# Latent cross-attention, differential self-attention and FP4-quantised feed-forward on Trainium

A Trainium2 kernel in Tile, and a series of changes to it. Each change is traced through the code, then its result is given.

The kernel updates 1024 latent rows, held as eight SBUF tiles `cm.x`, in stages: latent projections in `_latents`, cross-attention over 16 batches, self-attention over eight tiles, and a feed-forward block with FP4-rounded weights. Each large product uses operands split into a high and a low F32R part, so one product is three matmul terms accumulated in one PSUM tile. PE multiplies, ACT makes high parts and evacuates PSUM, the vector engine and GpSimd make low parts and normalise, and DMAs from the sync queue bring in weights and context. Buffers are tagged tiles: `slots` tags `s0` to `s11` have one buffer each, PSUM has three `mm`, two `sim` and one `av` buffer, and the `work` pools reuse tags across stages. The framework derives semaphore waits from the order in which the code reads and writes each tile, and `during`/`then` place side work at numbered steps of the latent stage.

## The inputs

The reference program's inputs, by name, type and shape:

~~~text
x: float32 [16, 64, 512]
ctx_1024: float32 [16, 512, 512]
mask_BxS2_bf1: bool [16, 512]
L0_xattn_g_x: float32 [512]
L0_xattn_b_x: float32 [512]
L0_xattn_g_l: float32 [512]
L0_xattn_b_l: float32 [512]
L0_xattn_w_q: float32 [512, 512]
L0_xattn_w_kv: float32 [512, 1024]
L0_xattn_w_out: float32 [512, 512]
L0_xattn_g_o: float32 [512]
L0_xattn_b_o: float32 [512]
L0_attn_Wq: float32 [512, 512]
L0_attn_Wk: float32 [512, 512]
L0_attn_Wv: float32 [512, 512]
L0_attn_Wo: float32 [512, 512]
L0_attn_lambda_q1: float32 [32]
L0_attn_lambda_k1: float32 [32]
L0_attn_lambda_q2: float32 [32]
L0_attn_lambda_k2: float32 [32]
L0_attn_ln_w: float32 [64]
L0_attn_ln_b: float32 [64]
L0_ffn_w_gate: float32 [1408, 512]
L0_ffn_w_up: float32 [1408, 512]
L0_ffn_w_down: float32 [512, 1408]
~~~

## The kernel

This version passes the check below. Parts that the changes do not touch are left out, as marked.

~~~python
import math
from contextlib import ExitStack
import concourse.bass as bass
import concourse.tile as tile
from concourse import mybir
from concourse.masks import make_identity
from concourse._compat import with_exitstack
F32 = mybir.dt.float32
F32R = mybir.dt.float32r
U32 = mybir.dt.uint32
U8 = mybir.dt.uint8
AF = mybir.ActivationFunctionType
ALU = mybir.AluOpType
AX = mybir.AxisListType
PSUM = bass.MemoryType.PSUM
DRAM = bass.MemoryType.DRAM
P = 128
D = 512
KC = D // P
B = 16
S = 64
N = 512
NJ = N // P
NT = B * S // P
FF = 1408
BLK = 16
CHUNKS = [(at, min(D, FF - at)) for at in range(0, FF, D)]
MASKED = 3.0e38
BIG = 3.4e38
LN_EPS = 1e-5
RMS_EPS = 1e-8
HEAD_DIM = 32
LAMBDA_INIT = 0.8 - 0.6 * math.exp(-0.3 * 12)
MAGIC = 1.5 * 2.0**22
SHADE = 2.0**-21
def f32(t):
    return t.bitcast(F32)
class Common:
    def __init__(self, ctx, tc):
        nc = tc.nc
        self.tc, self.nc = tc, nc
        const = ctx.enter_context(tc.tile_pool(name="const", bufs=1))
        self.const = const
        self.ident = const.tile([P, P], F32, tag="ident", name="ident")
        make_identity(nc, self.ident)
        self.mhalf = const.tile([P, 8], F32, tag="mhalf", name="mhalf")
        nc.gpsimd.memset(self.mhalf, -0.5)
        self.mmagic = const.tile([P, 1], F32, tag="mmagic", name="mmagic")
        nc.gpsimd.memset(self.mmagic, -MAGIC)
        self.masked = const.tile([P, 1], F32, tag="masked", name="masked")
        nc.gpsimd.memset(self.masked, -MASKED)
        self.rsw, self.rsT = (const.tile([P, 32], F32, tag=n, name=n) for n in ("rsw", "rsT"))
        nc.gpsimd.memset(self.rsw, 0.0)
        self.x_mv = const.tile([P, NT, 3], F32, tag="x_mv", name="x_mv")
        self.x = [const.tile([P, D], F32, tag=f"x{t}", name=f"x{t}") for t in range(NT)]
        self.small = ctx.enter_context(tc.tile_pool(name="small", bufs=4))
        self.slots = ctx.enter_context(tc.tile_pool(name="slots", bufs=1))
        self.ps_mm = ctx.enter_context(tc.tile_pool(name="ps_mm", bufs=3, space=PSUM))
        self.ps_sim = ctx.enter_context(tc.tile_pool(name="ps_sim", bufs=2, space=PSUM))
        self.ps_av = ctx.enter_context(tc.tile_pool(name="ps_av", bufs=1, space=PSUM))
    def in_order(self):
        last = {}
        for ins in self.nc.cur_bb.bb.instructions:
            if ins.engine in last:
                self.tc.add_manual_dep(
# ... lines 66 to 71 left out
    def slot(self, n, name, dt=F32R, shape=(P, KC, D)):
        return self.slots.tile(list(shape), dt, tag=f"s{n}", name=name)
    def mm(self, name):
        return self.ps_mm.tile([P, D], F32, tag="mm", name=name)
    def tr(self, name):
        return self.ps_mm.tile([P, D], F32, tag="mm", name=name)
    def two(self, name):
        return self.ps_sim.tile([P, 2, D], F32, tag="sim", name=name)
    def product(self, *args, **kwargs):
        for _ in self.terms(*args, **kwargs):
            pass
    def terms(self, ps, parts, ks, start=True, stop=True):
        terms = [(0, 2), (0, 3), (1, 2)]
        n, last = 0, len(terms) * len(ks) - 1
        for i, j in terms:
# ... lines 87 to 92 left out
            yield
    def split(self, hi, lo, src, by=None):
        self.nc.scalar.copy(hi, src)
        (by or self.nc.vector).tensor_tensor(lo, src, f32(hi), ALU.subtract)
    def rstd(self, var, n, eps, scale, name):
        nc = self.nc
        r = self.small.tile([P, n], F32, tag=f"rstd{n}", name=f"rstd_{name}")
        nc.gpsimd.tensor_scalar(r, var, scale, eps, ALU.mult, ALU.add)
        nc.gpsimd.tensor_tensor(r, r, self.mhalf[:, :n], ALU.pow)
        return r
    def moments(self, src, name, out=None):
        nc = self.nc
        st = self.small.tile([P, 6], F32, tag="st", name=f"st_{name}")
        mv = out if out is not None else self.small.tile([P, 2], F32, tag="mv", name=f"mv_{name}")
        nc.vector.bn_stats(st, src)
        nc.vector.bn_aggr(mv, st)
        r = mv[:, 1:2]
        nc.gpsimd.tensor_scalar(r, r, 1.0, LN_EPS, ALU.mult, ALU.add)
        nc.gpsimd.tensor_tensor(r, r, self.mhalf[:, :1], ALU.pow)
        return mv
    def normalize(self, dst, src, name, mv=None):
        mv = self.moments(src, name) if mv is None else mv
        self.nc.vector.tensor_scalar(dst, src, mv[:, 0:1], mv[:, 1:2], ALU.subtract, ALU.mult)
# ... lines 116 to 120 left out
    def shifted(self, dst, src, mv):
        self.nc.scalar.activation(dst, src, AF.Identity, bias=mv[:, 2:3], scale=mv[:, 1:2])
    def transpose_chunks(self, pt, src, n):
        for c in range(n):
            self.nc.tensor.transpose(
                pt[:, c * P : (c + 1) * P], src[:, c * P : (c + 1) * P], self.ident
            )
# ... lines 128 to 130 left out
    def fp4_steps(self, pool, w, n, name, first=None, second=None, tag="q_e"):
# ... lines 132 to 134 left out
        def blocks(t):
            return t.rearrange("p (n b) -> p n b", b=BLK)
        def spread(t):
            return t.unsqueeze(2).to_broadcast([P, nb, BLK])
        m = self.small.tile([P, nb], F32, tag="q_m", name=f"qm_{name}")
        s = self.small.tile([P, nb], F32, tag="q_s", name=f"qs_{name}")
        e = pool.tile([P, n], F32, tag=tag, name=f"qe_{name}")
# ... lines 142 to 158 left out
GB = 4
GT = GB // 2
class Scratch:
    def __init__(self, ctx, tc):
        pool = ctx.enter_context(tc.tile_pool(name="scratch", bufs=1, space=DRAM))
        def dram(name, shape):
            return pool.tile(shape, F32, tag=name, name=name)
# ... lines 166 to 175 left out
class Quantise:
    EVERY = 4
# ... lines 178 to 189 left out
    def home(self, w1, w2):
        self.w1, self.w2 = w1, w2
    def tick(self, new=True):
        if new and self.jobs and self.clock % self.EVERY == 0:
            self.active.append(self.piece(*self.jobs.pop()))
        self.clock += 1
        self.active = [job for job in self.active if next(job, None)]
    def finish(self, all=False):
        while self.active or (all and self.jobs):
            self.tick(all)
    def piece(self, which, c, k, src):
        cm, nc = self.cm, self.cm.nc
        name, n = f"{which}_{c}_{k}", src.shape[1]
        w = self.w2.tile([P, D], F32, tag="tri", bufs=3, name=f"qw_{name}")[:, :n]
# ... lines 204 to 207 left out
        hl = self.w1.tile([P, 2, D], F32R, tag="q_hl", name=f"qhl_{name}")[:, :, :n]
# ... lines 209 to 216 left out
class Context:
# ... lines 218 to 221 left out
    def load(self, b):
        if b < B:
            self.nat[b] = self.cm.slot(11, f"nat_{b}", F32)
            self.cm.nc.sync.dma_start(self.nat[b], self.i["ctx"][b].rearrange("(j p) d -> p j d", p=P))
            self.mv[b] = self.cm.small.tile([P, NJ, 2], F32, tag="cmv", name=f"cmv_{b}")
    def stats(self, b, j):
        if b < B:
            nc = self.cm.nc
            st = self.cm.small.tile([P, 6], F32, tag="st", name=f"cst_{b}_{j}")
            nc.vector.bn_stats(st, self.nat[b][:, j, :])
            nc.vector.bn_aggr(self.mv[b][:, j, :], st)
    def spread(self, b):
# ... lines 234 to 237 left out
        rs = self.rs[b] = cm.small.tile([P, NJ], F32, tag="rs", name=f"rs_{b}")
# ... lines 239 to 248 left out
    def every(self, b):
        if b < B:
            self.row[b] = self.cm.slots.tile([P, N], F32, tag="row", bufs=2, name=f"row_{b}")
            self.cm.nc.sync.dma_start(self.row[b], self.sc.rs[b].to_broadcast([P, N]))
    def fetch(self, b, c):
        if b < B:
            if self.raw is None:
                self.raw = self.cm.slot(10, "raw", F32)
            self.cm.nc.sync.dma_start(self.raw[:, c, :], self.i["ctxT"][b][c * P : (c + 1) * P, :])
    def high(self, b, c):
        if b < B:
            if c == 0:
                self.done[b] = tuple(
                    self.cm.slot(6 + 2 * (b % 2) + h, f"x{h}_{b}") for h in range(2)
                )
            self.cm.nc.scalar.copy(self.done[b][0][:, c, :], self.raw[:, c, :])
    def low(self, b, c):
        if b < B:
            hi, lo = (t[:, c, :] for t in self.done[b])
            by = (self.cm.nc.vector, self.cm.nc.gpsimd)[c % 2]
            by.tensor_tensor(lo, self.raw[:, c, :], f32(hi), ALU.subtract)
class CrossWeights:
    NAMES = ("g_l", "b_l", "b_x", "g_x")
    def __init__(self, cm, i):
        self.cm, self.i = cm, i
        self.vec = cm.const.tile([P, len(self.NAMES) * KC], F32, tag="vec", name="vec")
# ... lines 275 to 277 left out
        self.bq, self.bv = (cm.const.tile([P, KC], F32, tag=n, name=n) for n in ("bq", "bv"))
    def load(self, pool):
        self.rows = pool.tile([len(self.NAMES) * KC, P], F32, tag="vec", name="vec_rows")
        for n, name in enumerate(self.NAMES):
            self.cm.nc.sync.dma_start(
                self.rows[n * KC : (n + 1) * KC, :], self.i[name].rearrange("(c p) -> c p", p=P)
            )
    def turn(self):
        cm, nc = self.cm, self.cm.nc
        n = len(self.NAMES) * KC
        pt = cm.tr("vec_t")[:, :n]
        nc.tensor.transpose(pt, self.rows, cm.ident[:n, :n])
        nc.scalar.copy(self.vec, pt)
        nc.gpsimd.tensor_tensor(self.bl, self.bl, self.bx, ALU.subtract)
class SelfConstants:
    def __init__(self, cm, i):
        self.cm, self.i = cm, i
        nc, const = cm.nc, cm.const
        self.cos = const.tile([P, HEAD_DIM], F32, tag="cos", name="cos")
        self.sin = const.tile([P, HEAD_DIM], F32, tag="sin", name="sin")
        self.neglam = const.tile([P, 1], F32, tag="neglam", name="neglam")
        self.lnwb = const.tile([P, 2], F32, tag="lnwb", name="lnwb")
    def load(self):
        cm, nc, i = self.cm, self.cm.nc, self.i
        nc.sync.dma_start(self.cos, i["cos"])
        nc.sync.dma_start(self.sin, i["sin"])
        self.lv = cm.const.tile([P, 4, HEAD_DIM], F32, tag="lv", name="lv")
        for n, name in enumerate(("lq1", "lq2", "lk1", "lk2")):
            nc.sync.dma_start(self.lv[:, n, :], i[name].partition_broadcast(P))
    def work(self):
        cm, nc, lv = self.cm, self.cm.nc, self.lv
        nc.vector.tensor_tensor(lv[:, :2, :], lv[:, :2, :], lv[:, 2:, :], ALU.mult)
        dots = cm.const.tile([P, 2], F32, tag="dots", name="dots")
# ... lines 311 to 314 left out
    def load_norm(self, pool):
        self.rows = pool.tile([2, P], F32, tag="lnwb", name="lnwb_rows")
# ... lines 317 to 322 left out
    def turn_norm(self):
        cm, nc = self.cm, self.cm.nc
        pt = cm.ps_av.tile([P, D], F32, tag="av", name="lnwb_t")[:, :2]
        nc.tensor.transpose(pt, self.rows, cm.ident[:2, :2])
        nc.vector.tensor_scalar(self.lnwb, pt, 1.0 - LAMBDA_INIT, None, ALU.mult)
def latents(tc, cm, sc, i, cw, cx, sa):
    with ExitStack() as ctx:
        _latents(ctx, tc, cm, sc, i, cw, cx, sa)
def _latents(ctx, tc, cm, sc, i, cw, cx, sa):
    nc = tc.nc
    pool = ctx.enter_context(tc.tile_pool(name="l_1", bufs=1, reuse_waits="tile"))
    groups = [range(g * GT, (g + 1) * GT) for g in range(NT // GT)]
    ones = pool.tile([P, P], F32, tag="ones", name="ones")
    nc.gpsimd.memset(ones, 1.0 / D)
    w_q = cm.slot(4, "wqh"), cm.slot(5, "wql")
    w_k = tuple(pool.tile([P, KC, D], F32R, tag=f"wk{h}", name=f"wk{h}") for h in "hl")
    w_v = cm.slot(8, "wvh"), cm.slot(9, "wvl")
    cw.w_k = cm.slot(0, "xkh"), cm.slot(1, "xkl")
    cw.w_v = cm.slot(2, "xvh"), cm.slot(3, "xvl")
    source = {"q": i["w_q"], "k": i["w_kv"][:, :D], "v": i["w_kv"][:, D:]}
    raws, lns, rows, zs, mvs, sums = {}, {}, {}, {}, {}, {}
    def load(*tiles):
        for p in tiles:
            nc.sync.dma_start(cm.x[p], i["x"][p * P : (p + 1) * P, :])
    def weight(name, *ks):
        for k in ks:
            raws[name, k] = pool.tile([P, D], F32, tag="raw", bufs=9, name=f"raw_{name}_{k}")
            nc.sync.dma_start(raws[name, k], source[name][k * P : (k + 1) * P, :])
    def high(name, w, k):
        nc.scalar.copy(w[0][:, k, :], raws[name, k])
    def low(name, w, k):
        by = (nc.vector, nc.gpsimd)[k % 2]
        by.tensor_tensor(w[1][:, k, :], raws[name, k], f32(w[0][:, k, :]), ALU.subtract)
    def split(name, w, *ks):
        for k in ks:
            high(name, w, k)
            low(name, w, k)
    def moments(p):
        st = cm.small.tile([P, 6], F32, tag="st", name=f"st_l_{p}")
        mv = mvs[p] = cm.small.tile([P, 2], F32, tag="mv", name=f"mv_l_{p}")
        nc.vector.bn_stats(st, cm.x[p])
        nc.vector.bn_aggr(mv, st)
        r = mv[:, 1:2]
        nc.gpsimd.tensor_scalar(r, r, 1.0 + LN_EPS, LN_EPS * LN_EPS, ALU.mult, ALU.add)
        nc.gpsimd.tensor_tensor(r, r, cm.mhalf[:, :1], ALU.pow)
    def norm(p):
        zs[p] = pool.tile([P, D], F32, tag="lz", bufs=2, name=f"lz_{p}")
        cm.normalize(zs[p], cm.x[p], f"l_{p}", mvs.pop(p))
    def turn(p):
        g, n = divmod(p, GT)
        if n == 0:
            lns[g] = tuple(
                pool.tile([P, KC, GT * P], F32R, tag=f"ln{h}", bufs=2, name=f"ln{h}_{g}") for h in "hl"
            )
        pt = cm.tr(f"lt_{p}")
        cm.transpose_chunks(pt, zs.pop(p), KC)
        ln = pool.tile([P, KC, P], F32, tag="ln", bufs=2, name=f"ln_{p}")
        for k in range(KC):
            src, scale, bias = pt[:, k * P : (k + 1) * P], cw.gl[:, k : k + 1], cw.bl[:, k : k + 1]
            if p == 1:
                nc.vector.tensor_scalar(ln[:, k, :], src, scale, bias, ALU.mult, ALU.add)
            else:
                nc.scalar.activation(ln[:, k, :], src, AF.Identity, bias=bias, scale=scale)
        rows[p] = ln
    def halves(p):
        g, n = divmod(p, GT)
        ln = rows.pop(p)
        hi, lo = (t[:, :, n * P : (n + 1) * P] for t in lns[g])
        nc.vector.tensor_copy(hi, ln)
        nc.vector.tensor_tensor(lo, ln, f32(hi), ALU.subtract)
    def bias(name, k):
        if k == 0:
            sums["b", name] = pool.tile([P, D], F32, tag="ws", name=f"ws_b{name}")
            nc.vector.tensor_scalar(sums["b", name], raws[name, 0], cw.bx[:, :1], None, ALU.mult)
        else:
            acc = sums["b", name]
            nc.vector.scalar_tensor_tensor(
                acc, raws[name, k], cw.bx[:, k : k + 1], acc, ALU.mult, ALU.add
            )
    def bias_sum(name, out, factor):
        ps = cm.ps_av.tile([P, D], F32, tag="av", name=f"b{name}")[:, :KC]
        acc = sums.pop(("b", name))
        for m in range(KC):
            nc.tensor.matmul(
                ps[:, m : m + 1],
                lhsT=acc[:, m * P : (m + 1) * P],
# ... lines 409 to 412 left out
        nc.vector.tensor_scalar(out, ps, D * factor, None, ALU.mult)
    def scale(name, *ks):
        for k in ks:
            nc.scalar.mul(raws[name, k], raws[name, k], cw.gx[:, k : k + 1])
    def add(name, k):
        if k == 1:
            sums[name] = pool.tile([P, D], F32, tag="ws", name=f"ws_{name}")
# ... lines 420 to 422 left out
    def mean(name):
        sums[name, "ps"] = cm.ps_av.tile([P, D], F32, tag="av", name=f"mean_{name}")
        nc.tensor.matmul(sums[name, "ps"], lhsT=ones, rhs=sums[name], start=True, stop=True)
    def centre(name, k):
        nc.vector.tensor_tensor(raws[name, k], raws[name, k], sums[name, "ps"], ALU.subtract)
    todo = {}
    def during(n, do, *args):
        todo.setdefault(n, []).append((do, args))
    done = 0
    def then():
        nonlocal done
        for do, args in todo.pop(done, ()):
            do(*args)
        done += 1
    def heads(g, what, w, dst, scale, bias=None):
        hi, lo = lns[g]
        st = pool.tile([P, KC, GT * P], F32, tag=f"{what}st", name=f"{what}st_{g}")
        def take(m, ps):
            if bias is None:
                nc.scalar.copy(st[:, m, :], ps)
            else:
                nc.scalar.activation(
                    st[:, m, :], ps, AF.Identity, bias=bias[:, m : m + 1], scale=scale
                )
        late = 3 if (g, what) == (0, "k") else 0
        made = []
        for m in range(KC):
            cols = slice(m * P, (m + 1) * P)
            ps = cm.mm(f"l{what}_{g}_{m}")[:, : GT * P]
            terms = cm.terms(
                ps,
                lambda k, cols=cols: (w[0][:, k, cols], w[1][:, k, cols], hi[:, k, :], lo[:, k, :]),
                range(KC),
            )
            made.append((m, ps, terms))
            if m < late:
                next(terms)
                next(terms)
            if m < late - 1:
                continue
            for at, done, steps in made:
                for _ in steps:
                    pass
                then()
                take(at, done)
            made = []
        nc.sync.dma_start(dst[g], st)
    def values(g):
        hi, lo = lns[g]
        for n, p in enumerate(groups[g]):
            rows = slice(n * P, (n + 1) * P)
            ps = cm.mm(f"lv_{p}")
            cm.product(
                ps,
                lambda k: (hi[:, k, rows], lo[:, k, rows], w_v[0][:, k, :], w_v[1][:, k, :]),
                range(KC),
            )
            vst = pool.tile([P, D], F32, tag="vst", bufs=2, name=f"vst_{p}")
            then()
            nc.scalar.copy(vst, ps)
            nc.sync.dma_start(sc.v[p], vst)
    load(0)
    cw.load(pool)
    load(1)
    weight("k", *range(KC))
    weight("q", *range(KC))
    weight("v", 0)
    load(2, 3)
    moments(0)
    moments(1)
    cw.turn()
    norm(0)
    norm(1)
    high("k", w_k, 0)
    turn(0)
    turn(1)
    halves(0)
    for k in range(1, KC):
        high("k", w_k, k)
    halves(1)
    for k in range(KC):
        low("k", w_k, k)
    for k in range(KC):
        high("q", w_q, k)
    for k in range(KC):
        low("q", w_q, k)
    weight("v", 1, 2, 3)
    load(4, 5, 6, 7)
    sa.load_norm(pool)
    cx.load(0)
    for k in range(KC):
        during(0, bias, "q", k)
    during(3, bias_sum, "q", cw.bq, S**-0.5)
    during(16, sa.turn_norm)
    for k in range(KC):
        during(1 + k, high, "v", w_v, k)
        during(2 + k, low, "v", w_v, k)
        during(7 + k, bias, "v", k)
    during(12, bias_sum, "v", cw.bv, 1.0)
    for n in range(2, NT):
        first = 10 * (n // 2 - 1) + (4 if n < 4 else 0)
        during(first + n % 2, moments, n)
        during(first + 2, norm, n)
    during(9, weight, "k", *range(KC))
    during(20, weight, "v", *range(KC))
    during(20, mean, "k")
    during(30, mean, "v")
    for j in range(NJ):
# ... lines 531 to 537 left out
        during(31 + j, centre, "v", j)
        during(32 + j, high, "v", cw.w_v, j)
        during(33 + j, low, "v", cw.w_v, j)
        during(34 + j, cx.high, 0, j)
        during(35 + j, cx.low, 0, j)
        during(35 + j, cx.stats, 1, j)
        during(36 + j, cx.fetch, 1, j)
# ... lines 545 to 548 left out
    during(19, cx.flat, 0)
    during(19, cx.load, 1)
    during(22, cx.every, 0)
    during(39, cx.spread, 1)
    during(39, cx.load, 2)
    for g, _ in enumerate(groups):
        heads(g, "k", w_k, sc.k, 1.0)
        heads(g, "q", w_q, sc.q, S**-0.5, cw.bq)
        if g + 1 < len(groups):
            for p in groups[g + 1]:
                turn(p)
                halves(p)
        values(g)
    assert not todo
def cross_attention(tc, cm, sc, i, cw, cx, w1, w2, att, quant):
    nc = tc.nc
    quant.home(w1, w2)
    w_k, w_v = cw.w_k, cw.w_v
    w_o = cm.slot(4, "woh"), cm.slot(5, "wol")
    masks, queries = [], []
    for e in range(2):
        t = w2.tile([P, S + N + S + KC * S], F32, tag=f"fx{e}", name=f"mask{e}")
# ... lines 571 to 574 left out
    for name in ("g_o", "b_o"):
        rows_o[name] = w2.tile([P, D], F32, tag=name, name=name)
# ... lines 577 to 582 left out
    def begin(b):
# ... lines 584 to 588 left out
        mu = w1.tile([P, N], U8, tag="mu", name=f"mu_{b}")
# ... lines 590 to 592 left out
        vl = w2.tile([P, D], F32, tag="two_l", bufs=2, name=f"vl_{b}")
# ... lines 594 to 600 left out
        state[b] = dict(mu=mu, vl=vl, k=[], v=[], tot=cm.small.tile([P, KC], F32, tag="tot", name=f"tot_{b}"))
    def mask(b):
        if b < B:
            nc.scalar.activation(
                masks[b % 2][:, S : S + N], state[b]["mu"], AF.Identity, bias=cm.masked, scale=MASKED
            )
    homes = [(w2, "four0"), (w1, "four1"), (w1, "four2"), (w1, "k0"), (w1, "k1"), (w1, "k2")]
    ends = {}
    def around(b, *ms):
        for m in ms if b < B else ():
            pool, tag = homes[(b * KC + m) % len(homes)]
            g, n = divmod(b, GB)
            mine = slice(n * S, (n + 1) * S)
            k = ends[b, m] = pool.tile([P, S + N + S], F32, tag=tag, name=f"k_{b}_{m}")
            with nc.allow_non_contiguous_dma(reason="the latents of a batch"):
                nc.sync.dma_start(k[:S, S + N :], sc.k[g][:S, m, mine])
                nc.sync.dma_start(k[S:, :S], sc.k[g][S:, m, mine])
    def keys(b, m):
        k = ends.pop((b, m))
        hi, lo = cx.done[b]
        cols = slice(m * P, (m + 1) * P)
        ps = cm.mm(f"pk_{b}_{m}")
        cm.product(
            ps, lambda c: (w_k[0][:, c, cols], w_k[1][:, c, cols], hi[:, c, :], lo[:, c, :]), range(KC)
        )
        nc.vector.tensor_tensor(k[:, S : S + N], ps, cx.row[b], ALU.mult)
        state[b]["k"].append(k)
    def values(b, t):
        hi, lo = cx.done[b]
        cols = slice(t * P, (t + 1) * P)
        ps = cm.mm(f"pv_{b}_{t}")
        cm.product(
            ps,
            lambda k: (hi[:, k, cols], lo[:, k, cols], w_v[0][:, k, :], w_v[1][:, k, :]),
            range(KC),
        )
        v = w1.tile([P, D], F32, tag="v", bufs=4, name=f"v_{b}_{t}")
        nc.scalar.mul(v, ps, cx.rs[b][:, t : t + 1])
        state[b]["v"].append(v)
# ... lines 640 to 655 left out
    def softmax(b, a):
        st = state[b]
        st["pr", a] = w1.tile([P, 2, N + S], F32, tag="pr", bufs=2, name=f"pr_{b}_{a}")
        def two(t):
            return t.rearrange("p (h n) -> p h n", h=2)
        for r, ps in enumerate(st.pop(("sim", a))):
            mask = masks[b % 2][:, columns_of(r)[0]]
            pr = st["pr", a][:, r, :]
            least = cm.small.tile([P, 1], F32, tag="least", name=f"least_{b}_{a}_{r}")
# ... lines 665 to 671 left out
    def turn(b, a, r):
        st = state[b]
        pt = cm.tr(f"prt_{b}_{a}_{r}")
        cm.transpose_chunks(pt, st["pr", a][:, r, columns_of(r)[1]], NJ)
        turned(b, a, r, pt)
    def turned(b, a, r, pt):
        prT = w1.tile([P, NJ, P], F32, tag="prT", bufs=4, name=f"prT_{b}_{a}_{r}")
# ... lines 679 to 686 left out
    def turn_latents(b):
        st = state[b]
        prl = w2.tile([P, 2, P], F32, tag="two_h", bufs=2, name=f"prl_{b}")
        pt = cm.tr(f"prlt_{b}")[:, : 2 * P].rearrange("p (n q) -> p n q", q=P)
        for a in range(2):
            pr = st.pop(("pr", a)).rearrange("p r t -> p (r t)")
            nc.tensor.transpose(pt[:, a, :], pr[:, N : N + P], cm.ident)
        nc.scalar.copy(prl, pt)
        st["prl"] = prl
    def weigh(b, a, r):
        st = state[b]
        prT = st.pop(("prT", a, r))
        if (a, r) == (0, 0):
            st["av"] = cm.ps_av.tile([P, KC, S], F32, tag="av", name=f"av_{b}")
        lat = (st["prl"][:, a, :], st["vl"])
        pairs = [(prT[:, j, :], st["v"][j]) for j in range(NJ - 1)]
        pairs += [lat, (prT[:, NJ - 1, :], st["v"][NJ - 1])]
        for n, (w, v) in enumerate(pairs):
            for c in range(2):
                rows = slice(c * S, (c + 1) * S)
                at = (4 * a + 2 * c + r) * S
                nc.tensor.matmul(
                    st["av"][rows, 2 * a + r, :],
                    lhsT=w[:, rows],
                    rhs=v[:, at : at + S],
                    start=(n == 0),
                    stop=(n == len(pairs) - 1),
                )
    def collect(b):
        p, e = divmod(b, 2)
        st = state.pop(b)
        rt = cm.small.tile([P, KC], F32, tag="rt", name=f"rt_{b}")
        nc.vector.reciprocal(rt, st["tot"])
        if e == 0:
            state["o", p] = w1.tile([P, 2, 2, 2, S], F32, tag="o", bufs=2, name=f"o_{p}")
# ... lines 722 to 730 left out
    def out_turn(p):
# ... lines 732 to 734 left out
        oh = w1.tile([P, KC, P], F32R, tag="oh", name=f"oh_{p}")
        ol = w2.tile([P, KC, P], F32R, tag="ol", name=f"ol_{p}")
# ... lines 737 to 745 left out
    def out_product(p):
        oh, ol = state.pop(("oT", p))
        po = cm.mm(f"po_{p}")
        cm.product(
            po, lambda k: (oh[:, k, :], ol[:, k, :], w_o[0][:, k, :], w_o[1][:, k, :]), range(KC)
        )
        state["po", p] = po, cm.moments(po, f"o_{p}")
    def out_norm(p):
        po, mv = state.pop(("po", p))
        z = w2.tile([P, D], F32, tag="one", name=f"oz_{p}")
        cm.normalize(z, po, f"o_{p}", mv)
        state["oz", p] = z
    def out_add(p):
        z = state.pop(("oz", p))
        nc.gpsimd.tensor_tensor(z, z, rows_o["g_o"], ALU.mult)
        nc.gpsimd.tensor_tensor(z, z, rows_o["b_o"], ALU.add)
        nc.gpsimd.tensor_tensor(cm.x[p], cm.x[p], z, ALU.add)
    def out_moments(p):
        cm.shift(cm.x[p], f"a_{p}", cm.x_mv[:, p, :])
    raw_o = {}
    def load_o(k):
        raw_o[k] = w1.tile([P, D], F32, tag="o", bufs=2, name=f"raw_wo_{k}")
        nc.sync.dma_start(raw_o[k], i["w_out"][k * P : (k + 1) * P, :])
    def weight_o(k):
        raw = raw_o.pop(k)
        cm.split(w_o[0][:, k, :], w_o[1][:, k, :], raw, nc.gpsimd)
    def finish(b):
        for a in range(2):
            for r in range(2):
                weigh(b, a, r)
        collect(b)
# ... lines 777 to 780 left out
    for b in range(B):
        def tick():
            if b:
                quant.tick()
        done = (b - 3) // 2 if b >= 3 and b % 2 else None
        last = b == B - 1
        keys(b, 0)
        if last:
            att.load("Wq")
            att.load("Wk")
        cx.high(b + 1, 0)
        if b >= 4 and b % 2 == 0:
            out_moments((b - 4) // 2)
        tick()
        keys(b, 1)
        cx.low(b + 1, 0)
        cx.high(b + 1, 1)
        tick()
        if b:
            turn_both(b - 1)
            turn_latents(b - 1)
        if done is not None:
            out_turn(done)
        keys(b, 2)
        cx.fetch(b + 2, 0)
        cx.flat(b + 1)
        cx.low(b + 1, 1)
        cx.high(b + 1, 2)
        tick()
        if last:
            att.split("Wq", 0, 1)
        if b:
            finish(b - 1)
# ... lines 814 to 825 left out
        cx.every(b + 1)
        cx.low(b + 1, 3)
        cx.stats(b + 2, 0)
        tick()
        if last:
            att.split("Wq", 3)
            att.load("Wv")
        if b == 0:
            load_o(0)
            load_o(1)
        values(b, 1)
        begin(b + 1)
# ... lines 838 to 840 left out
        if b == 0:
            weight_o(0)
            weight_o(1)
            load_o(2)
            load_o(3)
        if last:
            att.norm(0)
            att.split("Wk", 0, 1)
        turn(b, 0, 0)
        turn(b, 0, 1)
        scores(b, 1)
        softmax(b, 1)
        around(b + 2, 0, 1)
        if done is not None:
            out_product(done)
        quant.tick()
        values(b, 2)
        cx.fetch(b + 2, 3)
        cx.stats(b + 2, 2)
        quant.tick()
        if done is not None:
            out_norm(done)
            out_add(done)
        if b == 0:
            weight_o(2)
            weight_o(3)
        if b == 2:
            att.sa.load()
        if b == 5:
            att.sa.work()
        if last:
            att.split("Wk", 2, 3)
            att.load("Wo")
            att.turn(0)
        values(b, 3)
# ... lines 876 to 878 left out
        quant.tick()
        cx.load(b + 3)
    turn_both(B - 1)
    turn_latents(B - 1)
    att.product(0, "Wq")
    att.split("Wv", 0, 1)
    finish(B - 1)
    att.rope(0, "Wq")
    att.split("Wv", 2, 3)
# ... lines 888 to 890 left out
    out_turn(NT - 1)
    att.product(0, "Wv")
    att.values(0)
    out_moments(NT - 2)
    att.end(0, sum=False)
    att.split("Wo", 0, 1)
# ... lines 897 to 900 left out
    att.rope(1, "Wq")
    att.product(1, "Wv")
    att.values(1)
    att.rope(1, "Wk")
    att.norm(2)
    out_product(NT - 1)
    att.split("Wo", 2, 3)
    att.end(1)
    out_norm(NT - 1)
    assert not quant.active and not quant.jobs
    return {2: lambda: out_add(NT - 1), 3: lambda: out_moments(NT - 1)}
class SelfAttention:
    RAW = {"Wq": 10, "Wk": 11, "Wv": 10, "Wo": 11}
    HOME = {"Wq": 6, "Wk": 0, "Wv": 8, "Wo": 2}
    def __init__(self, cm, i, sa, w1, w2):
        self.cm, self.nc, self.i, self.sa, self.w1, self.w2 = cm, cm.nc, i, sa, w1, w2
        self.W, self.st = {}, {}
    def load(self, name):
        raw = self.st[name, "raw"] = self.cm.slot(self.RAW[name], f"{name}r", F32)
        self.nc.sync.dma_start(raw, self.i[name].rearrange("(k p) n -> p k n", p=P))
    def split(self, name, *ks):
        cm, raw = self.cm, self.st[name, "raw"]
        if ks[0] == 0:
            at = self.HOME[name]
            self.W[name] = cm.slot(at, f"{name}h"), cm.slot(at + 1, f"{name}l")
        hi, lo = self.W[name]
        for k in ks:
            cm.split(hi[:, k, :], lo[:, k, :], raw[:, k, :], (self.nc.vector, self.nc.gpsimd)[k % 2])
    def norm(self, t):
        cm = self.cm
        z = self.w2.tile([P, D], F32, tag="tri", bufs=3, name=f"z_{t}")
        cm.shifted(z, cm.x[t], cm.x_mv[:, t, :])
        self.st["z", t] = z
    def turn(self, t):
        cm, w2 = self.cm, self.w2
        pt = cm.tr(f"zt_{t}")
        cm.transpose_chunks(pt, self.st.pop(("z", t)), KC)
        zh = w2.tile([P, KC, P], F32R, tag="two_h", bufs=2, name=f"zh_{t}")
        zl = w2.tile([P, KC, P], F32R, tag="two_l", bufs=2, name=f"zl_{t}")
        cm.split(zh, zl, pt.rearrange("p (k n) -> p k n", n=P))
        self.st["zT", t] = zh, zl
    def product(self, t, name):
        zh, zl = self.st["zT", t]
        ps = self.cm.two(f"{name}_{t}")[:, 0, :] if name == "Wk" else self.cm.mm(f"{name}_{t}")
        wh, wl = self.W[name]
        self.cm.product(
            ps, lambda k: (zh[:, k, :], zl[:, k, :], wh[:, k, :], wl[:, k, :]), range(KC)
        )
        self.st["ps", t, name] = ps
    def values(self, t):
        v = self.st["v", t] = self.w1.tile([P, D], F32, tag="v", bufs=4, name=f"v_{t}")
        self.nc.scalar.copy(v, self.st.pop(("ps", t, "Wv")))
    def rope(self, t, name):
        nc, w1, sa = self.nc, self.w1, self.sa
        ps = self.st.pop(("ps", t, name))
        name = f"{name[1]}_{t}"
        G = D // HEAD_DIM
        cos = sa.cos.unsqueeze(1).to_broadcast([P, G, HEAD_DIM])
        sin = sa.sin.rearrange("p (n two) -> p n two", two=2)
        pairs = ps.rearrange("p (g n two) -> p g n two", g=G, two=2)
        c = w1.tile([P, D], F32, tag="prT", bufs=4, name=f"rc_{name}")
        s = w1.tile([P, D], F32, tag="o", bufs=2, name=f"rs_{name}")
        turned = s.rearrange("p (g n two) -> p g n two", g=G, two=2)
        def by_head(t):
            return t.rearrange("p (g n) -> p g n", g=G)
        nc.vector.tensor_tensor(by_head(c), by_head(ps), cos, ALU.mult)
        for n in range(2):
            nc.vector.tensor_tensor(
                turned[:, :, :, n],
                pairs[:, :, :, 1 - n],
                sin[:, :, n].unsqueeze(1).to_broadcast([P, G, HEAD_DIM // 2]),
                ALU.mult,
            )
        nc.gpsimd.tensor_tensor(c, c, s, ALU.add)
        self.st[name[0], t] = c
    def turn_qk(self, t):
        cm = self.cm
        for what, tag in (("q", "q_e"), ("k", "k0")):
            pt = cm.tr(f"{what}t_{t}")
            cm.transpose_chunks(pt, self.st.pop((what, t)), KC)
            turned = self.w1.tile([P, KC, P], F32, tag=tag, name=f"{what}T_{t}")
# ... lines 982 to 998 left out
    def softmax(self, t):
        nc = self.nc
        mx = self.cm.small.tile([P, 16], F32, tag="mx", name=f"mx_{t}")
        ex = self.st["ex", t] = self.w1.tile([P, 16, S], F32, tag="q_hl", name=f"ex_{t}")
# ... lines 1003 to 1016 left out
    def sum(self, t):
        nc = self.nc
        sm = self.st["sm", t] = self.cm.small.tile([P, 16], F32, tag="sm", name=f"sm_{t}")
        nc.vector.tensor_reduce(sm, self.st["ex", t], AX.X, ALU.add)
        nc.vector.reciprocal(sm, sm)
        second = sm.rearrange("p (h two c) -> p h two c", h=2, two=2)[:, :, 1, :]
        nc.vector.tensor_scalar_mul(second, second, self.sa.neglam)
    def mix(self, t):
        nc = self.nc
        ex, sm = self.st.pop(("ex", t)), self.st.pop(("sm", t))
        nc.vector.tensor_tensor(ex, ex, sm.unsqueeze(2).to_broadcast([P, 16, S]), ALU.mult)
        w = self.st["w", t] = self.w1.tile([P, 8, S], F32, tag="k1", name=f"w_{t}")
        both = ex.rearrange("p (h two c) t -> p h two c t", h=2, two=2)
        nc.gpsimd.tensor_tensor(
            w.rearrange("p (c h) t -> p h c t", h=2), both[:, :, 0], both[:, :, 1], ALU.add
        )
    def turn_w(self, t):
        cm, nc = self.cm, self.nc
        w = self.st.pop(("w", t))
        pt = cm.tr(f"wt_{t}").rearrange("p (h n) -> p h n", n=S)
        for h in range(8):
            for e in range(2):
                rows = slice(e * S, (e + 1) * S)
                nc.tensor.matmul(
                    pt[rows, h, :],
                    lhsT=w[rows, h, :],
                    rhs=cm.ident[rows, rows],
                    start=True,
                    stop=True,
                )
        wT = self.st["wT", t] = self.w2.tile([P, 8, S], F32, tag="four0", name=f"wT_{t}")
        nc.scalar.copy(wT, pt)
    def weigh(self, t):
        v, wT = self.st.pop(("v", t)), self.st.pop(("wT", t))
        po = self.st["po", t] = self.cm.ps_av.tile([P, 8, S], F32, tag="av", name=f"o_{t}")
        for h in range(8):
            for e in range(2):
                rows = slice(e * S, (e + 1) * S)
                self.nc.tensor.matmul(
                    po[rows, h, :],
                    lhsT=wT[rows, h, :],
                    rhs=v[rows, h * S : (h + 1) * S],
                    start=True,
                    stop=True,
                )
    def squares(self, t):
        o = self.st["o", t] = self.w1.tile([P, 8, S], F32, tag="oh", name=f"on_{t}")
        self.nc.scalar.activation(o, self.st["po", t], AF.Square)
    def rms(self, t):
        cm = self.cm
        ms = cm.small.tile([P, 8], F32, tag="ms", name=f"ms_{t}")
        self.nc.vector.tensor_reduce(ms, self.st["o", t], AX.X, ALU.add)
        self.st["r", t] = cm.rstd(ms, 8, RMS_EPS, 1.0 / S, f"o_{t}")
    def scale(self, t):
        r = self.st.pop(("r", t)).unsqueeze(2).to_broadcast([P, 8, S])
        self.nc.vector.tensor_tensor(self.st["o", t], self.st.pop(("po", t)), r, ALU.mult)
    def turn_o(self, t):
        cm, nc, sa = self.cm, self.nc, self.sa
        o = self.st.pop(("o", t))
        pt = cm.tr(f"ot_{t}")
        cm.transpose_chunks(pt, o.rearrange("p h d -> p (h d)"), KC)
        oT = self.w2.tile([P, KC, P], F32, tag="ol", name=f"oT_{t}")
        nc.scalar.activation(
            oT,
            pt.rearrange("p (k n) -> p k n", n=P),
            AF.Identity,
            bias=sa.lnwb[:, 1:2],
            scale=sa.lnwb[:, 0:1],
        )
        oh = self.w1.tile([P, KC, P], F32R, tag="pr", bufs=2, name=f"oh_{t}")
        ol = self.w1.tile([P, KC, P], F32R, tag="pr", bufs=2, name=f"ol_{t}")
        cm.split(oh, ol, oT, nc.gpsimd)
        self.st["oT", t] = oh, ol
    def out(self, t):
# ... lines 1091 to 1097 left out
        self.nc.vector.tensor_tensor(cm.x[t], ps, cm.x[t], ALU.add)
    def end(self, n, sum=True):
        if n < NT:
            self.turn_qk(n)
        if 0 <= n - 1:
            self.turn_w(n - 1)
        if n + 1 < NT:
            self.turn(n + 1)
        if n < NT:
            self.scores(n)
        if 0 <= n - 1:
            self.weigh(n - 1)
            self.squares(n - 1)
        if n < NT:
            self.softmax(n)
            self.exp(n)
        if 0 <= n - 1:
            self.rms(n - 1)
        if n < NT and sum:
            self.sum(n)
    def rest(self, ff, last):
        first, second = (ff.norm_steps(t) for t in range(2))
        norms = iter(first[:5] + second[:1] + first[5:] + second[1:])
        parts = {3: (1, 1), 4: (1, 1), 5: (2, 2), 6: (2, 1), 7: (1, 2)}
        def steps(n, part):
            for _ in range(parts[n][part] if n in parts else 0):
                next(norms)()
        for n in range(2, NT):
            self.product(n, "Wq")
# ... lines 1127 to 1132 left out
            self.rope(n, "Wq")
            self.product(n, "Wv")
            if n == NT - 1:
                ff.weights(("u", 1), ("d", 0))
# ... lines 1137 to 1139 left out
            self.rope(n, "Wk")
            steps(n, 0)
            if n == NT - 1:
                ff.turn(0)
            self.out(n - 2)
            last.get(n, lambda: None)()
            if n == 2:
                ff.weights(("g", 0), ("u", 0))
            steps(n, 1)
            self.end(n)
        assert not list(norms)
# ... lines 1151 to 1177 left out
class FeedForward:
# ... lines 1179 to 1184 left out
    def weights(self, *names):
# ... lines 1186 to 1197 left out
        for w, c in names:
            src = self.sc.dn[c] if w == "d" else self.sc.gu[w, c]
            _, _, nk, n = src.shape
            for h, home in enumerate(at[w, c]):
# ... lines 1202 to 1204 left out
                else:
                    pieces = []
                    for x, tag in enumerate(home):
                        many = 2 if tag in ("four1", "four2", "q_hl", "pr") else 1
                        t = self.w1.tile(
# ... lines 1210 to 1216 left out
    def norm(self, t):
        for step in self.norm_steps(t):
            step()
    def norm_steps(self, t):
        cm, w2, st = self.cm, self.w2, self.st
        def begin():
            st["mv", t] = mv = cm.small.tile([P, 3], F32, tag="mv3", name=f"mv_f_{t}")
            cm.shift(cm.x[t], f"f_{t}", mv)
        def norm():
            z = st["z", t] = w2.tile([P, D], F32, tag=("g_o", "b_o")[t % 2], name=f"fz_{t}")
            cm.shifted(z, cm.x[t], st.pop(("mv", t)))
            st["fp4", t] = cm.fp4_steps(w2, z, D, f"x_{t}", True, True, tag="one")
        return [begin, norm] + 5 * [lambda: next(st["fp4", t])]
    def turn(self, t):
        cm, w2 = self.cm, self.w2
        pt = cm.tr(f"xt_{t}")
        cm.transpose_chunks(pt, self.st.pop(("z", t)), KC)
        both = w2.tile([P, 2, KC, P], F32R, tag=f"fx{t % 2}", name=f"fx_{t}")
        cm.split(both[:, 0], both[:, 1], pt.rearrange("p (k n) -> p k n", n=P))
        self.st["x", t] = both[:, 0], both[:, 1]
# ... lines 1237 to 1241 left out
    def gate(self, s):
        t, c = s
        both = self.cm.two(f"gu_{t}_{c}")
        self.st["gu", s] = [both[:, w, : CHUNKS[c][1]] for w in range(2)]
        self.half(s, "g", self.st["gu", s][0])
    def up(self, s):
        self.half(s, "u", self.st["gu", s][1])
# ... lines 1249 to 1251 left out
    def gated(self, s):
# ... lines 1253 to 1256 left out
        h = w2.tile([P, D], F32, tag="tri", bufs=3, name=f"h_{t}_{c}")[:, :width]
# ... lines 1258 to 1263 left out
    def turn_h(self, s):
# ... lines 1265 to 1270 left out
        hh = w2.tile([P, KC, P], F32R, tag="two_h", bufs=2, name=f"hh_{t}_{c}")[:, :nk, :]
        hl = w2.tile([P, KC, P], F32R, tag="two_l", bufs=2, name=f"hl_{t}_{c}")[:, :nk, :]
        cm.split(hh, hl, pt[:, :n].rearrange("p (k n) -> p k n", n=P))
        self.st["hT", s] = hh, hl
    def down(self, s):
# ... lines 1276 to 1279 left out
        if c == 0:
            if t % 2:
                self.st["dn", t] = cm.mm(f"dn_{t}")
            else:
                self.st["dn", t] = cm.ps_av.tile([P, D], F32, tag="av", name=f"dn_{t}")
# ... lines 1285 to 1294 left out
        if last:
            y = self.w2.tile([P, D], F32, tag="ol", name=f"y_{t}")
# ... lines 1297 to 1315 left out
    def rest(self):
        for n in range(3, len(self.steps) + 3):
            self.step(n)
@with_exitstack
def kernel_body(ctx: ExitStack, tc: tile.TileContext, i: dict, out: bass.AP):
# ... lines 1321 to 1327 left out
    w2 = ctx.enter_context(tc.tile_pool(name="work_2", bufs=1, reuse_waits="tile"))
    w1 = ctx.enter_context(tc.tile_pool(name="work_1", bufs=1, reuse_waits="tile"))
# ... lines 1330 to 1334 left out
_INS = {
# ... lines 1336 to 1361 left out
def _rope_tables():
# ... lines 1363 to 1369 left out
    return [np.ascontiguousarray(np.tile(a, (P // S, 1)).astype(np.float32)) for a in (cos, sin)]
# ... lines 1371 to 1373 left out
def kernel(**inputs):
# ... lines 1375 to 1391 left out
    for name, a in given.items():
        arrays[f"in_{name}_dram"] = a
        args[name] = nc.dram_tensor(
            f"in_{name}_dram", a.shape, _mybir.dt.from_np(a.dtype), kind="ExternalInput"
        ).ap()
    out = nc.dram_tensor("out_0_dram", (B * S, D), F32, kind="ExternalOutput").ap()
# ... lines 1398 to 1402 left out
~~~

## The check

Each version is built for the chip and then run in the instruction-level simulator with its race detector on. The run must end, and the outputs must be finite and agree with the reference within bounds. A version can fail by a data race (a PSUM bank conflict among them), a semaphore race, a deadlock, NaN or inf, wrong values, a read of memory that it has not written, or a refusal by the build. The simulator fills memory that was never written with NaN and refuses most reads of bytes that still belong to an earlier tile. Tile gives a tile its slot at its first write; tiles of one tag take their slots in the order in which the code first writes them, while other ready work may be reordered; a deadlock over slots is found when the kernel is built.

## Change 1, to the kernel above

~~~diff
--- before.py
+++ after.py
@@ -893,7 +893,7 @@
     att.values(0)
     out_moments(NT - 2)
     att.end(0, sum=False)
-    att.split("Wo", 0, 1)
+    att.high("Wo", *range(KC))
     att.sum(0)
     att.product(1, "Wq")
     att.mix(0)
@@ -904,11 +904,14 @@
     att.rope(1, "Wk")
     att.norm(2)
     out_product(NT - 1)
-    att.split("Wo", 2, 3)
+    att.low("Wo", 0, 1)
+    out_norm(NT - 1)
+    att.low("Wo", 2, 3)
     att.end(1)
-    out_norm(NT - 1)
     assert not quant.active and not quant.jobs
     return {2: lambda: out_add(NT - 1), 3: lambda: out_moments(NT - 1)}
+def by_half(t):
+    return t.rearrange("p (c h) d -> p h c d", h=2)
 class SelfAttention:
     RAW = {"Wq": 10, "Wk": 11, "Wv": 10, "Wo": 11}
     HOME = {"Wq": 6, "Wk": 0, "Wv": 8, "Wo": 2}
@@ -919,13 +922,21 @@
         raw = self.st[name, "raw"] = self.cm.slot(self.RAW[name], f"{name}r", F32)
         self.nc.sync.dma_start(raw, self.i[name].rearrange("(k p) n -> p k n", p=P))
     def split(self, name, *ks):
-        cm, raw = self.cm, self.st[name, "raw"]
+        for k in ks:
+            self.high(name, k)
+            self.low(name, k)
+    def high(self, name, *ks):
         if ks[0] == 0:
             at = self.HOME[name]
-            self.W[name] = cm.slot(at, f"{name}h"), cm.slot(at + 1, f"{name}l")
+            self.W[name] = self.cm.slot(at, f"{name}h"), self.cm.slot(at + 1, f"{name}l")
+        for k in ks:
+            self.nc.scalar.copy(self.W[name][0][:, k, :], self.st[name, "raw"][:, k, :])
+    def low(self, name, *ks):
         hi, lo = self.W[name]
         for k in ks:
-            cm.split(hi[:, k, :], lo[:, k, :], raw[:, k, :], (self.nc.vector, self.nc.gpsimd)[k % 2])
+            (self.nc.vector, self.nc.gpsimd)[k % 2].tensor_tensor(
+                lo[:, k, :], self.st[name, "raw"][:, k, :], f32(hi[:, k, :]), ALU.subtract
+            )
     def norm(self, t):
         cm = self.cm
         z = self.w2.tile([P, D], F32, tag="tri", bufs=3, name=f"z_{t}")
~~~

The change divides `SelfAttention.split` into `high` and `low`, makes all the high parts of `Wo` before `att.sum(0)`, makes the low parts later, and runs `out_norm(NT - 1)` between them. Two things are to be checked: whether each `low` reads a `hi` slice already written and a raw tile still held in slot 11, and whether `out_norm` finds its `po` and moments intact before `att.end(1)` claims `mm` slots.

`att.high("Wo", *range(KC))` passes 0, 1, 2, 3, so `ks[0] == 0` creates the tiles of slots 2 and 3, and ACT copies all four slices of `hi`. Both `att.low` calls stand later, behind `out_product(NT - 1)`, so each `f32(hi[:, k, :])` has a writer earlier in the code and the read waits for it. `split` calls `high` with a single `k`, so it creates tiles only at `k` 0. The raw tile entered slot 11 at `att.load("Wo")`, behind `att.split("Wk", 2, 3)`, the last reader of the previous holder. `cx.load(b + 3)` acts only for `b < B`, and at `b` 15 it gets 18. The next weight claims are `ff.weights` in `rest`, after both `low` calls. The raw tile is held throughout.

`out_product(NT - 1)` leaves `po` in one `mm` tile and its moments in an `mv` tile. Only `att.low("Wo", 0, 1)` separates it from `out_norm`: two subtractions that touch neither PSUM nor `mv`. `att.end(1)` claims four `mm` tiles through `turn_qk`, `turn_w` and `turn`, but now after `po`'s last reader. The `one` tile for `z` was freed by `out_add(6)`.

Verdict: it passes the check.

Result: the version passed the check.

## Change 2, to the kernel above

~~~diff
--- before.py
+++ after.py
@@ -445,7 +445,8 @@
                     st[:, m, :], ps, AF.Identity, bias=bias[:, m : m + 1], scale=scale
                 )
         late = 3 if (g, what) == (0, "k") else 0
-        made = []
+        lag = 2 if (g, what) == (0, "q") else 0
+        made, ready = [], []
         for m in range(KC):
             cols = slice(m * P, (m + 1) * P)
             ps = cm.mm(f"l{what}_{g}_{m}")[:, : GT * P]
@@ -455,17 +456,19 @@
                 range(KC),
             )
             made.append((m, ps, terms))
-            if m < late:
-                next(terms)
-                next(terms)
             if m < late - 1:
                 continue
-            for at, done, steps in made:
-                for _ in steps:
-                    pass
+            for _ in range(3):
+                for _, _, steps in made:
+                    next(steps)
+            for _ in made:
                 then()
-                take(at, done)
+            ready += made
             made = []
+            while len(ready) > lag:
+                take(*ready.pop(0)[:2])
+        for at, done, _ in ready:
+            take(at, done)
         nc.sync.dma_start(dst[g], st)
     def values(g):
         hi, lo = lns[g]
@@ -481,17 +484,16 @@
             then()
             nc.scalar.copy(vst, ps)
             nc.sync.dma_start(sc.v[p], vst)
-    load(0)
+    load(0, 1)
     cw.load(pool)
-    load(1)
     weight("k", *range(KC))
     weight("q", *range(KC))
     weight("v", 0)
     load(2, 3)
     moments(0)
-    moments(1)
     cw.turn()
     norm(0)
+    moments(1)
     norm(1)
     high("k", w_k, 0)
     turn(0)
~~~

The change interleaves the product terms of `heads`, delays the `take` calls of the first query group by two, and moves the second tile's load and moments. Two things are to be checked: whether three `next(steps)` calls issue every matmul of a product before its `take`, and whether the three `mm` buffers cover all tiles left unread while `ready` lags.

`terms` lists three pairs, and its `yield` sits in the body of `for i, j in terms`, so each `next` issues one pair over four `ks`. Three calls issue 12 matmuls, matching `last` = 11, and stop at the third `yield` without exhausting the generator. For group 0 `k`, the three rounds at `m` 2 interleave products 0 to 2. Each accumulates in its own [128, 512] fp32 tile, a whole 2 KiB bank, so no product's start clears another's bits. Three `then()` calls and three takes follow, and `m` 3 runs alone. Every `take` follows its full product.

For group 0 `q`, `ready` holds one tile after `m` 0, two after `m` 1 and three after `m` 2, when `take(0)` is called. Only then does `m` 3 claim a fourth tile. Its slot is released by `take(0)`, which needs product 0 and `cw.bq`; `bias_sum` wrote that at step 3, inside the `k` heads. Steps 4 to 7 run the printed `high`, `low`, `moments`, `norm` and `bias`, none of which claims `mm`. The last two takes precede the next `turn`.

`load(0, 1)` and `moments(1)` both precede `norm(1)`.

Verdict: it passes the check.

Result: the version passed the check.

## Change 3, on top of change 2

~~~diff
--- before.py
+++ after.py
@@ -350,8 +350,8 @@
             nc.sync.dma_start(raws[name, k], source[name][k * P : (k + 1) * P, :])
     def high(name, w, k):
         nc.scalar.copy(w[0][:, k, :], raws[name, k])
-    def low(name, w, k):
-        by = (nc.vector, nc.gpsimd)[k % 2]
+    def low(name, w, k, by=None):
+        by = by or (nc.vector, nc.gpsimd)[k % 2]
         by.tensor_tensor(w[1][:, k, :], raws[name, k], f32(w[0][:, k, :]), ALU.subtract)
     def split(name, w, *ks):
         for k in ks:
@@ -384,12 +384,15 @@
             else:
                 nc.scalar.activation(ln[:, k, :], src, AF.Identity, bias=bias, scale=scale)
         rows[p] = ln
-    def halves(p):
-        g, n = divmod(p, GT)
-        ln = rows.pop(p)
-        hi, lo = (t[:, :, n * P : (n + 1) * P] for t in lns[g])
-        nc.vector.tensor_copy(hi, ln)
-        nc.vector.tensor_tensor(lo, ln, f32(hi), ALU.subtract)
+    def upper(*tiles):
+        for p in tiles:
+            g, n = divmod(p, GT)
+            nc.vector.tensor_copy(lns[g][0][:, :, n * P : (n + 1) * P], rows[p])
+    def lower(*tiles):
+        for p in tiles:
+            g, n = divmod(p, GT)
+            hi, lo = (t[:, :, n * P : (n + 1) * P] for t in lns[g])
+            nc.vector.tensor_tensor(lo, rows.pop(p), f32(hi), ALU.subtract)
     def bias(name, k):
         if k == 0:
             sums["b", name] = pool.tile([P, D], F32, tag="ws", name=f"ws_b{name}")
@@ -498,12 +501,12 @@
     high("k", w_k, 0)
     turn(0)
     turn(1)
-    halves(0)
     for k in range(1, KC):
         high("k", w_k, k)
-    halves(1)
+    upper(0, 1)
+    lower(0, 1)
     for k in range(KC):
-        low("k", w_k, k)
+        low("k", w_k, k, nc.vector)
     for k in range(KC):
         high("q", w_q, k)
     for k in range(KC):
@@ -514,7 +517,7 @@
     cx.load(0)
     for k in range(KC):
         during(0, bias, "q", k)
-    during(3, bias_sum, "q", cw.bq, S**-0.5)
+    during(5, bias_sum, "q", cw.bq, S**-0.5)
     during(16, sa.turn_norm)
     for k in range(KC):
         during(1 + k, high, "v", w_v, k)
@@ -552,14 +555,14 @@
     during(19, cx.load, 1)
     during(22, cx.every, 0)
     during(39, cx.spread, 1)
-    during(39, cx.load, 2)
     for g, _ in enumerate(groups):
         heads(g, "k", w_k, sc.k, 1.0)
         heads(g, "q", w_q, sc.q, S**-0.5, cw.bq)
         if g + 1 < len(groups):
             for p in groups[g + 1]:
                 turn(p)
-                halves(p)
+                upper(p)
+                lower(p)
         values(g)
     assert not todo
 def cross_attention(tc, cm, sc, i, cw, cx, w1, w2, att, quant):
@@ -780,6 +783,7 @@
     mask(0)
     around(0, 0, 1, 2, 3)
     around(1, 0, 1)
+    cx.load(2)
     for b in range(B):
         def tick():
             if b:
@@ -795,6 +799,9 @@
             out_moments((b - 4) // 2)
         tick()
         keys(b, 1)
+        if b == 1:
+            weight_o(2)
+            weight_o(3)
         cx.low(b + 1, 0)
         cx.high(b + 1, 1)
         tick()
@@ -840,11 +847,6 @@
         cx.fetch(b + 2, 2)
         cx.stats(b + 2, 1)
         tick()
-        if b == 0:
-            weight_o(0)
-            weight_o(1)
-            load_o(2)
-            load_o(3)
         if last:
             att.norm(0)
             att.split("Wk", 0, 1)
@@ -864,8 +866,10 @@
             out_norm(done)
             out_add(done)
         if b == 0:
-            weight_o(2)
-            weight_o(3)
+            weight_o(0)
+            weight_o(1)
+            load_o(2)
+            load_o(3)
         if b == 2:
             att.sa.load()
         if b == 5:
@@ -1119,8 +1123,8 @@
             self.sum(n)
     def rest(self, ff, last):
         first, second = (ff.norm_steps(t) for t in range(2))
-        norms = iter(first[:5] + second[:1] + first[5:] + second[1:])
-        parts = {3: (1, 1), 4: (1, 1), 5: (2, 2), 6: (2, 1), 7: (1, 2)}
+        norms = iter(first[:3] + second[:1] + first[3:4] + second[1:2] + first[4:] + second[2:])
+        parts = {3: (1, 0, 1), 4: (2, 1, 1), 5: (1, 1, 1), 6: (1, 1, 0), 7: (1, 1, 1)}
         def steps(n, part):
             for _ in range(parts[n][part] if n in parts else 0):
                 next(norms)()
@@ -1149,6 +1153,7 @@
                 ff.weights(("g", 0), ("u", 0))
             steps(n, 1)
             self.end(n)
+            steps(n, 2)
         assert not list(norms)
         ff.gate((0, 0))
         self.scale(NT - 2)
~~~

The change splits `halves` into `upper` and `lower`, delays the query `bias_sum`, `cx.load(2)` and the `weight_o` calls, and reorders the feed-forward norm steps. Two things are to be checked: whether `weight_o(2)` and `weight_o(3)` release both `o` slots before `collect(0)` needs one, and whether `cw.bq` is written before the first delayed query `take` reads it.

Tag `o` has two buffers. At `b` 0, `load_o(0)` and `load_o(1)` fill them, `weight_o(0)` and `weight_o(1)` read them, and `load_o(2)` and `load_o(3)` refill them. At `b` 1, `weight_o(2)` and `weight_o(3)` come right after `keys(b, 1)`. `finish(0)`, which calls `collect(0)`, stands behind `keys(b, 2)` of the same trip. Both slots therefore have their last readers in the code before `o_0` is first written. `w_o` is first multiplied by `out_product(0)` at `b` 3, after all four slices exist.

The four `then()` calls of `heads(0, "k", ...)` are steps 0 to 3. In the query heads, `m` 0 runs step 4 and `m` 1 runs step 5, where `bias_sum` writes `cw.bq`. With `lag` 2, the first `take` comes at `m` 2, after step 6, so its bias is written. The `ws` tile that `bias_sum` reads was filled at step 0, and the next `ws` claim is `bias("v", 0)` at step 7.

`cx.load(2)` still precedes `cx.stats(b + 2, 0)` at `b` 0. The norm steps total 2+4+3+2+3 = 14, two lists of seven, and the second `begin` falls at `n` 4, after `self.out(1)` at `n` 3.

Verdict: it passes the check.

Result: the version passed the check.

## Change 4, on top of change 3

~~~diff
--- before.py
+++ after.py
@@ -888,9 +888,9 @@
     turn_latents(B - 1)
     att.product(0, "Wq")
     att.split("Wv", 0, 1)
+    att.split("Wv", 2, 3)
     finish(B - 1)
     att.rope(0, "Wq")
-    att.split("Wv", 2, 3)
     att.norm(1)
     att.product(0, "Wk")
     att.rope(0, "Wk")
@@ -911,8 +911,8 @@
     att.norm(2)
     out_product(NT - 1)
     att.split("Wo", 2, 3)
+    out_norm(NT - 1)
     att.end(1)
-    out_norm(NT - 1)
     assert not quant.active and not quant.jobs
     return {2: lambda: out_add(NT - 1), 3: lambda: out_moments(NT - 1)}
 class SelfAttention:
@@ -954,8 +954,11 @@
         )
         self.st["ps", t, name] = ps
     def values(self, t):
-        v = self.st["v", t] = self.w1.tile([P, D], F32, tag="v", bufs=4, name=f"v_{t}")
-        self.nc.scalar.copy(v, self.st.pop(("ps", t, "Wv")))
+        v = self.st["v", t] = self.w1.tile([P, 2, KC, S], F32, tag="v", bufs=4, name=f"v_{t}")
+        ps = self.st.pop(("ps", t, "Wv")).rearrange("p (c h d) -> p c h d", h=2, d=S)
+        for e in range(2):
+            for h in range(2):
+                self.nc.scalar.copy(v[h * S : (h + 1) * S, e], ps[e * S : (e + 1) * S, :, h, :])
     def rope(self, t, name):
         nc, w1, sa = self.nc, self.w1, self.sa
         ps = self.st.pop(("ps", t, name))
@@ -1039,32 +1042,25 @@
     def turn_w(self, t):
         cm, nc = self.cm, self.nc
         w = self.st.pop(("w", t))
-        pt = cm.tr(f"wt_{t}").rearrange("p (h n) -> p h n", n=S)
-        for h in range(8):
-            for e in range(2):
-                rows = slice(e * S, (e + 1) * S)
-                nc.tensor.matmul(
-                    pt[rows, h, :],
-                    lhsT=w[rows, h, :],
-                    rhs=cm.ident[rows, rows],
-                    start=True,
-                    stop=True,
-                )
-        wT = self.st["wT", t] = self.w2.tile([P, 8, S], F32, tag="four0", name=f"wT_{t}")
-        nc.scalar.copy(wT, pt)
+        pt = cm.tr(f"wt_{t}")
+        cm.transpose_chunks(pt, w.rearrange("p h t -> p (h t)"), KC)
+        wT = self.st["wT", t] = self.w2.tile([P, KC, P], F32, tag="four0", name=f"wT_{t}")
+        nc.scalar.copy(wT, pt.rearrange("p (c n) -> p c n", n=P))
     def weigh(self, t):
         v, wT = self.st.pop(("v", t)), self.st.pop(("wT", t))
         po = self.st["po", t] = self.cm.ps_av.tile([P, 8, S], F32, tag="av", name=f"o_{t}")
-        for h in range(8):
-            for e in range(2):
-                rows = slice(e * S, (e + 1) * S)
-                self.nc.tensor.matmul(
-                    po[rows, h, :],
-                    lhsT=wT[rows, h, :],
-                    rhs=v[rows, h * S : (h + 1) * S],
-                    start=True,
-                    stop=True,
-                )
+        for c in range(KC):
+            for h in range(2):
+                rows = slice(h * S, (h + 1) * S)
+                for e in range(2):
+                    cols = slice(e * S, (e + 1) * S)
+                    self.nc.tensor.matmul(
+                        po[cols, 2 * c + h, :],
+                        lhsT=wT[rows, c, cols],
+                        rhs=v[rows, e, c, :],
+                        start=True,
+                        stop=True,
+                    )
     def squares(self, t):
         o = self.st["o", t] = self.w1.tile([P, 8, S], F32, tag="oh", name=f"on_{t}")
         self.nc.scalar.activation(o, self.st["po", t], AF.Square)
~~~

The change moves the last `Wv` splits and `out_norm(NT - 1)` earlier, and rebuilds self-attention's `values`, `turn_w` and `weigh` around full transposes of head pairs. Two things are to be checked: whether `values` places each batch's keys on the partitions where `wT` holds the matching head, and whether matmuls from the two row halves never write one bank and quadrant of `po` together.

`values` reads `ps` as columns (c, h, d), so head 2c+h of batch `e` lies on partitions `e * S` onward, and it copies that to `v[h * S : (h + 1) * S, e]`. `turn_w` transposes each 128-column chunk `c` of `w`, which puts the keys of head 2c+h on partitions `h * S` onward and both batches' queries in the columns. `weigh` pairs `wT[rows, c, cols]` with `v[rows, e, c, :]`: same head, same batch, same key rows. This place holds.

`po` is [128, 8, 64] fp32, 512 columns, exactly one 2 KiB bank. For `c` 0 and `h` 0, `e` 0, the stationary operand is `wT[0:64]` and the output is `po[0:64, 0, :]`. For `h` 1, `e` 0, it is `wT[64:128]`, another row tile, and the output is `po[0:64, 1, :]`: other columns, but the same bank and the same two quadrants. Between them stands only the `h` 0, `e` 1 matmul, so program order on PE is all that separates them. The Trainium skill, page "PSUM — Partial Sum Buffer", states that different row tiles writing one bank and quadrant collide unless software synchronises them.

The first `weigh`, called for tile 0 from `att.end(1)`, therefore races on `po`, and at 64 columns per matmul a chip would also raise the collision error.

Verdict: it fails with a data race.

Result: the version failed with a data race.

~~~text
PsumBankConflict: PSUM bank conflict (core 0): PE WRITE(o_0_7100) and the earlier PE WRITE(o_0_7100) both use PSUM bank 7, partitions 0-31, and nothing orders them: the earlier instruction is PE instruction #3541 and engine PE is only synchronized with PE instructions through #3504. PSUM collision: two Tensor Engine matmuls from different row tiles (stationary operands at SBUF partitions 0 and 64, tiling mode 64x64) write the same PSUM bank quadrant (partitions 0-63 and 0-63) without ordering. The PE array runs different row tiles of one tiling mode concurrently; on trn2 this is NRT error 1004 (PSUM_COLLISION) at 4 or more fp32 columns per matmul and silently wrong sums at 1-2 columns. Order the two with a semaphore wait, or put them on different banks. (neuron-cc's scheduler fences such pairs, in a pass concourse does not run; Tile serializes the accesses to each PSUM bank.)
[cut]
~~~

## Change 5, on top of change 3

~~~diff
--- before.py
+++ after.py
@@ -448,8 +448,7 @@
                     st[:, m, :], ps, AF.Identity, bias=bias[:, m : m + 1], scale=scale
                 )
         late = 3 if (g, what) == (0, "k") else 0
-        lag = 2 if (g, what) == (0, "q") else 0
-        made, ready = [], []
+        made = []
         for m in range(KC):
             cols = slice(m * P, (m + 1) * P)
             ps = cm.mm(f"l{what}_{g}_{m}")[:, : GT * P]
@@ -459,19 +458,17 @@
                 range(KC),
             )
             made.append((m, ps, terms))
+            if m < late:
+                next(terms)
+                next(terms)
             if m < late - 1:
                 continue
-            for _ in range(3):
-                for _, _, steps in made:
-                    next(steps)
-            for _ in made:
+            for at, done, steps in made:
+                for _ in steps:
+                    pass
                 then()
-            ready += made
+                take(at, done)
             made = []
-            while len(ready) > lag:
-                take(*ready.pop(0)[:2])
-        for at, done, _ in ready:
-            take(at, done)
         nc.sync.dma_start(dst[g], st)
     def values(g):
         hi, lo = lns[g]
@@ -888,9 +885,9 @@
     turn_latents(B - 1)
     att.product(0, "Wq")
     att.split("Wv", 0, 1)
+    att.split("Wv", 2, 3)
     finish(B - 1)
     att.rope(0, "Wq")
-    att.split("Wv", 2, 3)
     att.norm(1)
     att.product(0, "Wk")
     att.rope(0, "Wk")
@@ -911,8 +908,8 @@
     att.norm(2)
     out_product(NT - 1)
     att.split("Wo", 2, 3)
+    out_norm(NT - 1)
     att.end(1)
-    out_norm(NT - 1)
     assert not quant.active and not quant.jobs
     return {2: lambda: out_add(NT - 1), 3: lambda: out_moments(NT - 1)}
 class SelfAttention:
~~~

The change returns `heads` to its earlier loop without `lag`, taking each product right after its `then()`, and moves the last `Wv` splits and `out_norm(NT - 1)` earlier. Two things are to be checked: whether `bias_sum` has written `cw.bq` before the first query `take` reads it, and whether slots 8 and 9 have no pending readers that need `finish(B - 1)` when `Wv` is split.

`then()` numbers its steps from 0. `heads(0, "k", ...)` calls it three times at `m` 2 and once at `m` 3, using steps 0 to 3. In `heads(0, "q", ...)`, `late` is 0, so each `m` finishes its product, calls `then()` and calls `take` at once. At `m` 0 that is step 4, then `take(0, ps)`, an ACT activation with `bias=bias[:, m : m + 1]`, which is column 0 of `cw.bq`. The writer is `during(5, bias_sum, "q", cw.bq, S**-0.5)`, whose final `tensor_scalar` fills `cw.bq` at step 5, inside the trip for `m` 1.

Waits follow code order, so this first `take` has no earlier writer to wait for; instead the later `bias_sum` write must wait for it. The read meets a `cw.bq` that nothing has written. Whatever bytes it holds would be added to group 0's first 128 query dimensions.

Slots 8 and 9 last held `cx.done[15]`, read by `keys(15, m)` and `values(15, t)`, all issued before `att.split("Wv", 0, 1)` claims them. `finish(B - 1)` reads `prT`, `prl`, `vl` and `v` instead. That move is harmless, but the kernel has already failed in the latent stage.

Verdict: it reads memory that it has not written, or goes out of bounds.

Result: the version read memory that it had not written, or went out of bounds.

~~~text
RuntimeError: Attempt to read data for sbuf tensor bq_140 (id: 22) accessed memory that's uninitialized
~~~
